# A change to a kernel

A Trainium2 kernel in raw Bass. Each change is traced through the code before it is run; then its result is given, and at the end why.

## The inputs

From the reference program:

~~~python
kernel_name = 'mk_adj_preln_d2_adj_r2_16781a'
_drawn_inputs = setup_inputs
def setup_inputs(seed: int=0):
    np.random.seed(seed)
    _w = jnp.asarray
    def _rec_inputs():
        import jax
        import jax.numpy as jnp
        _gk = jax.random.key(seed)
        x = -0.0002928 + 1 * jax.random.normal(jax.random.fold_in(_gk, 1), (4096, 256), jnp.float32)
        _a = jax.random.bernoulli(jax.random.fold_in(_gk, 2), 0.000976562, (4096, 4096))
        _af = _a.astype(jnp.float32)
        adj = _af
        return (x, adj)
    x, adj = _rec_inputs()
    def _L0_gnn_setup():
        import jax, jax.numpy as jnp
        import numpy as np
        N = 4096
        D_IN = 256
        D_OUT = 256
        NEG_BIG = -9000000000000000.0
        key = jax.random.key(seed)
        kx, ka, kw, kb, kn, ke = jax.random.split(key, 6)
        x = jax.random.normal(kx, (N, D_IN), dtype=jnp.float32)
        adj = (jax.random.uniform(ka, (N, N)) > 0.9).astype(jnp.float32)
        stdv = 1.0 / np.sqrt(D_OUT)
        weight = jax.random.uniform(kw, (D_IN, D_OUT), minval=-stdv, maxval=stdv, dtype=jnp.float32)
        bias = jax.random.uniform(kb, (D_OUT,), minval=-stdv, maxval=stdv, dtype=jnp.float32)
        node_w = jax.random.uniform(kn, (D_IN, 1), minval=-1.0, maxval=1.0, dtype=jnp.float32)
        stdv_e = 1.0 / np.sqrt(D_IN)
        edge_w = jax.random.uniform(ke, (D_IN, D_IN), minval=-stdv_e, maxval=stdv_e, dtype=jnp.float32)
        return {'x': x, 'adj': adj, 'weight': weight, 'bias': bias, 'node_w': node_w, 'edge_w': edge_w}
    _L0_gnn_all = _L0_gnn_setup()
    _L0_gnn_in = {k: v for k, v in _L0_gnn_all.items() if k in ('weight', 'bias', 'node_w', 'edge_w')}
    del _L0_gnn_all
    def _L1_gnn_setup():
        import jax, jax.numpy as jnp
        import numpy as np
        N = 4096
        DIN = 256
        DOUT = 256
        key = jax.random.key(seed)
        k1, k2, k3 = jax.random.split(key, 3)
        H_in = jax.random.normal(k1, (N, DIN), dtype=jnp.float32)
        u = jax.random.uniform(k2, (N, N), dtype=jnp.float32)
        upper = (u < 0.005).astype(jnp.float32)
        upper = jnp.triu(upper, k=1)
        A = upper + upper.T
        limit = np.sqrt(6.0 / (DIN + DOUT)).astype(np.float32)
        W = jax.random.uniform(k3, (DIN, DOUT), dtype=jnp.float32, minval=-limit, maxval=limit)
        return {'H_in': H_in, 'A': A, 'W': W}
    _L1_gnn_all = _L1_gnn_setup()
    _L1_gnn_in = {k: v for k, v in _L1_gnn_all.items() if k in ('W',)}
    del _L1_gnn_all
    return {'x': x, 'adj': adj, 'L0_gnn_weight': _L0_gnn_in['weight'], 'L0_gnn_bias': _L0_gnn_in['bias'], 'L0_gnn_node_w': _L0_gnn_in['node_w'], 'L0_gnn_edge_w': _L0_gnn_in['edge_w'], 'L1_gnn_W': _L1_gnn_in['W']}
def setup_inputs(seed=0):
    import zlib
    import numpy as np
    out = dict(_drawn_inputs(seed))
    spreads = {}
    factors = {'L0_gnn_weight': 8.0, 'L0_gnn_node_w': 8.0, 'L0_gnn_edge_w': 8.0}
    for name, (base, spread) in spreads.items():
        noise = np.random.default_rng([zlib.crc32(name.encode()), seed]).standard_normal(out[name].shape)
        drawn = base * np.exp(spread * noise) if base else spread * noise
        out[name] = jnp.asarray(drawn.astype(out[name].dtype))
    for name, factor in factors.items():
        out[name] = (out[name] * factor).astype(out[name].dtype)
    return out
~~~

## The kernel

This version passes the check below. Parts that the changes do not touch are left out, as marked.

~~~python
from contextlib import ExitStack
import concourse.bass as bass
from concourse import mybir
F32 = mybir.dt.float32
BF16 = mybir.dt.bfloat16
I32 = mybir.dt.int32
U32 = mybir.dt.uint32
ALU = mybir.AluOpType
ACT = mybir.ActivationFunctionType
AX = mybir.AxisListType
P = 128
N = 4096
D = 256
T = N // P
KC = D // P
SC = 512
NS = N // SC
NEG_BIG = -9000000000000000.0
EPS = 1e-5
RMAX = bass.bass_isa.ReduceOp.max
BLK = 256
NBLK = N // BLK
KD = 5
TOP = 16
L = TOP + 4 + 2
# ... lines 26 to 44 stand in the diff
        self.sem, self.per = sem, per
    def by(self, ins):
        return ins.then_inc(self.sem, 1)
    def wait(self, eng, t, k=None):
        eng.wait_ge(self.sem, t * self.per + (self.per if k is None else k))
def edge_path(nc, flag, x, adj, w0, bias, node_w, edge_w, w1, out, table0, table1):
# ... lines 51 to 53 left out
    t1_t = table1[0:N, :].rearrange("(t p) d -> p t d", p=P)
    out_t = out.rearrange("(t p) d -> t p d", p=P)
    ctx = ExitStack()
    with ctx:
        def sb(name, shape, dt=F32):
            return ctx.enter_context(nc.sbuf_tensor(name, shape, dt))
        def bank(name):
            return ctx.enter_context(nc.psum_tensor(name, [P, SC], F32))
        def sem(name):
            return ctx.enter_context(nc.semaphore(name))
        def sig(name, per=1):
            return Signal(sem(name), per)
        X = sb("X", [P, T, D])
        G = sb("G", [P, T, GW])
        A = sb("A", [P, ABUF, N])
        AH = A[:].bitcast(BF16).rearrange("p b (n two) -> p b n two", two=2)[:, :, :, 1]
        HJ = sb("HJ", [P, SLOTS, CH, D])
        W = sb("W", [P, T, TOP + 8])
        VAL = sb("VAL", [P, T, L])
        PEN = sb("PEN", [P, T, L])
        DEG = sb("DEG", [P, T])
        CUM = sb("CUM", [P, LB, LO])
        HALF = sb("HALF", [P, T])
        NEGC = sb("NEGC", [P, T])
        NBR = sb("NBR", [P, T, CH], U32)
        ROW = sb("ROW", [P, T])
        SQ = sb("SQ", [P, T, 2])
        NATT = sb("NATT", [P, T])
# ... lines 82 to 87 stand in the diff
        MZ = sb("MZ", [P, KC, GW])
        EW = sb("EW", [P, KC, D])
        EWT = sb("EWT", [P, KC, D])
        W0 = sb("W0", [P, KC, D])
        W1 = sb("W1", [P, KC, D])
        BIAS = sb("BIAS", [P, D])
# ... lines 94 to 98 left out
        ident = sb("ident", [P, P])
        below = sb("below", [P, P])
        epos = sb("epos", [P, P])
        ones = sb("ones", [P, P])
        POW = sb("POW", [P, NBLK, P], BF16)
        C2 = sb("C2", [P, 2, BLK])
        PT = sb("PT", [P, BATCH, TOP + 2], U32)
# ... lines 106 to 109 left out
        DV = sb("DV", [P, BATCH, KD])
        PLC = sb("PLC", [P, BATCH, LO])
        LST = sb("LST", [P, LB, LC])
        DIST = sb("DIST", [P, 2, P])
        R = sb("R", [P, RING, P])
        RT = sb("RT", [P, RING, P])
# ... lines 116 to 118 left out
        prod = sb("prod", [P, 2, D])
        SD = sb("SD", [P, RING, KD])
        SO = sb("SO", [P, 2])
        SM = sb("SM", [P, 2, LO])
# ... lines 123 to 130 stand in the diff
        ZT = sb("ZT", [P, 2, KC, P])
# ... lines 132 to 150 stand in the diff
        c_pool, c_dve = sem("pool_constants"), sem("dve_constants")
        zero_in = sem("zero_rows_stored")
        ewt_ps, ewt_sb, m_ps, m_sb = (sem(n) for n in ("edge_w_turned", "edge_w_T_kept", "m_product", "m_kept"))
        stat0, aggr0 = sig("stats0"), sig("means0")
        ve0, sq0, rstd0, negm0 = (sig(n) for n in ("var0", "root0", "rstd0", "negmean0"))
        h0, xb, turned0, ht0, g_ps, g_sb = (sig(n) for n in ("h0", "x_plus_bias", "h0_turned", "h0T_kept", "g_product", "g_kept"))
# ... lines 157 to 163 stand in the diff
        match, jr, nbr, row, rtm = (sig(n) for n in ("match", "nbr_summed", "nbr", "edge_row", "edge_matrix"))
        gath = [sem(f"gathered{i}") for i in range(SLOTS)]
        gexp, score, scm, srow = sig("g_at_edges"), sig("scores", CH), sig("score_placed"), sig("scores_by_row")
        smask, smax, expd = sig("scores_masked", 2), sig("row_max"), sig("exponentials")
        inv, rscale = sig("row_inverse"), sig("row_scale")
        wt_ps, wedge, diag = sig("weights_at_edges"), sig("edge_weight"), sig("diagonals", CH)
        zt_ps, zt_sb, o_ps, x1, stat1, aggr1 = (sig(n) for n in ("z_product", "z_kept", "o_product", "x1", "stats1", "means1"))
        ve1, sq1, inv1, rd1, nm1 = (sig(n) for n in ("var1", "root1", "inverse1", "scale1", "negmean1"))
        h1 = sig("h1")
# ... lines 173 to 179 stand in the diff
        def late(i):
            a = EARLY + PER_I * i
            return range(a, min(a + PER_I, T)) if i >= 0 else range(0)
        @block.sync
        def _(sp):
# ... lines 185 to 200 left out
            for tab in (table0, table1):
                sp.dma_start(tab[N:N + 1, :], zrow[:]).then_inc(zero_in, 16)
            for i in range(NGRP):
                h0.wait(sp, (i + 1) * GRP - 1)
# ... lines 205 to 222 stand in the diff
            for s in stored:
                sp.wait_ge(s, 16 * (T // 2))
        @block.gpsimd
        def _(g):
            f = dict(allow_small_or_imprecise_dtypes=True)
            g.iota(col1[:], pattern=[[1, P]], base=1, channel_multiplier=0, **f).then_inc(c_pool, 1)
# ... lines 229 to 239 stand in the diff
            def gather(t, table, sems):
                for c in range(CH):
                    g.indirect_dma_start(out=HJ[:, t % SLOTS, c, :], out_offset=None, in_=table,
                                         in_offset=bass.IndirectOffsetOnAxis(ap=NBR[:, t, c:c + 1], axis=0)).then_inc(sems[t % SLOTS], 16)
            for t in range(T):
                nbr.wait(g, t)
                if t >= SLOTS:
                    zt_ps.wait(g, t - SLOTS)
                gather(t, table0, gath)
            g.wait_ge(stored1, 16 * len(GROUPS))
            for t in range(T):
                if t < SLOTS:
# ... lines 252 to 257 stand in the diff
        @block.vector
        def _(v):
            V = nc.vector
            V.memset(zrow[:], 0.0).then_inc(c_dve, 1)
            V.memset(ones_row[:], 1.0).then_inc(c_dve, 1)
            V.memset(ones[:], 1.0).then_inc(c_dve, 1)
            V.memset(SR[:, :, L:], NOWHERE).then_inc(c_dve, 1)
# ... lines 265 to 269 left out
            V.tensor_copy(EWT[:].rearrange("p c n -> p (c n)"), bZ[:]).then_inc(ewt_sb, 1)
            def v_stat(t):
                if t % GRP == 0:
                    v.wait_ge(in_x[t // GRP], 16)
                stat0.by(V.bn_stats(st[:, t % 2, :], X[:, t, :]))
                stat0.wait(v, t)
                aggr0.by(V.bn_aggr(MV[:, t, :], st[:, t % 2, :]))
# ... lines 277 to 283 stand in the diff
                turned0.wait(v, t)
                if t >= 4:
                    g_ps.wait(v, t - 4)
                ht0.by(V.tensor_copy(HT[:, t % 4].rearrange("p c n -> p (c n)"), bT[t % 2][:, 0:D]))
            def top(t):
                code.wait(v, t)
                top8.by(V.max(W[:, t, 0:8], bC[t % 2][:, 0:BLK]))
            def clear(t):
                top8.wait(v, t)
                cleared.by(V.match_replace(C2[:, t % 2, :], W[:, t, 0:8], bC[t % 2][:, 0:BLK], 0.0))
            def rest(t):
                cleared.wait(v, t)
                found.by(V.max(W[:, t, 8:16], C2[:, t % 2, :]))
            def decode(b):
                ts = slice(b * BATCH, (b + 1) * BATCH)
                ls = slice(b * BATCH % LB, b * BATCH % LB + BATCH)
                step = lambda k: dec.wait(v, b, k)
                WU = W[:, ts, :].bitcast(U32)
                found.wait(v, ts.stop - 1)
                dec.by(V.tensor_scalar(PT[:, :, 0:TOP], WU[:, :, 0:TOP], 0x7F800000, None, ALU.bitwise_and))
                step(1)
                dec.by(V.tensor_tensor(RES[:], W[:, ts, 0:TOP], PT[:, :, 0:TOP].bitcast(F32), ALU.subtract))
# ... lines 306 to 339 stand in the diff
                prefix.wait(v, b)
                place.by(V.tensor_tensor(PLC[:], CUM[:, ls, :], PFX.unsqueeze(2).broadcast_to([P, BATCH, LO]), ALU.add))
                half.wait(v, b)
                place.by(V.scalar_tensor_tensor(NEGC[:, ts], PFX, -1.0, HALF[:, ts], ALU.mult, ALU.subtract))
                place.wait(v, b, 1)
                place.by(V.tensor_tensor(LST[:, ls, L:L + LO], PLC[:], VAL[:, ts, KD:L], ALU.mult))
            def rows_matrix(t):
                dist.wait(v, t)
                if t >= RING:
                    wt_ps.wait(v, t - RING)
                rmat.by(V.tensor_scalar(R[:, t % RING, :], DIST[:, t % 2, :], HALF[:, t:t + 1], None, ALU.is_le))
            def matches(t):
                listed.wait(v, t)
                match.by(V.tensor_scalar(MAT[:, t % RING, :], PL[:, LO:2 * LO], par1[:], None, ALU.is_equal))
                row.by(V.tensor_copy(ROW[:, t:t + 1], PL[:, 2 * LO:]))
            def neighbours(t):
                match.wait(v, t)
                jr.by(V.tensor_tensor_reduce(out=tl[:], in0=PL[:, 0:LO], in1=MAT[:, t % RING, :], scale=1.0, scalar=0.0,
                                             op0=ALU.mult, op1=ALU.add, accum_out=js[:]))
            def last_neighbour(t):
                jr.wait(v, t)
                nbr.by(V.tensor_scalar(NBR[:, t, KD:CH], js[:], float(N), float(N), ALU.add, ALU.min))
            def edge_matrix(t, signal):
                row.wait(v, t)
                signal.by(V.tensor_scalar(RT[:, t % RING, :], col1[:], ROW[:, t:t + 1], None, ALU.is_equal))
# ... lines 365 to 382 left out
            def mask(t):
                if t >= 2:
                    expd.wait(v, t - 2)
                smask.by(V.tensor_tensor(SR[:, t % 2, 0:KD], PEN[:, t, 0:KD], SD[:, t % RING, :], ALU.subtract))
                srow.wait(v, t)
                smask.by(V.tensor_tensor(SR[:, t % 2, KD:L], PEN[:, t, KD:L], BR, ALU.subtract))
            def row_max(t):
                smask.wait(v, t)
                smax.by(V.tensor_reduce(MS[:, t % 2:t % 2 + 1], SR[:, t % 2, :], AX.X, ALU.min))
            def diagonal(t, k):
                if k == 0:
                    expd.wait(v, t)
                    if t >= 2:
                        zt_ps.wait(v, t - 2)
                diag.by(V.tensor_scalar(DG[:, t % 2, k, :], ident[:], EX[:, t % 2, k:k + 1], None, ALU.mult))
            def edge_weight(t):
                wt_ps.wait(v, t)
                wedge.by(V.tensor_tensor_reduce(out=tl[:], in0=WT, in1=MAT[:, t % RING, :], scale=1.0, scalar=0.0,
                                                op0=ALU.mult, op1=ALU.add, accum_out=WE[:, t % 2:t % 2 + 1]))
            def weighted_matrix(t):
# ... lines 403 to 412 stand in the diff
                if t % GRP == 0:
                    xb.wait(v, t // GRP)
                x1.by(V.scalar_tensor_tensor(X[:, t, :], bO[:, 0:D], rsn[:, t % 2:t % 2 + 1], X[:, t, :], ALU.mult, ALU.add))
            def stats1(t):
                x1.wait(v, t)
                stat1.by(V.bn_stats(st[:, t % 2, :], X[:, t, :]))
            def means1(t):
                stat1.wait(v, t)
                aggr1.by(V.bn_aggr(MV[:, t, :], st[:, t % 2, :]))
            def norm_a(i):
                a, b = GROUPS[i]
                aggr1.wait(v, b - 1)
                V.tensor_scalar_add(VE[:, 0:b - a, 0], MV[:, a:b, 1], EPS)
                ve1.by(V.tensor_scalar_add(VE[:, 0:b - a, 1], DEG[:, a:b], 1.0))
            def norm_b(i):
                a, b = GROUPS[i]
                sq1.wait(v, i)
                inv1.by(V.reciprocal(RT2[:, 0:b - a], RT2[:, 0:b - a]))
                inv1.wait(v, i)
                V.tensor_copy(DINV[:, a:b], RT2[:, 0:b - a, 1])
# ... lines 433 to 462 stand in the diff
                    V.reduce_max(zs[:, 0:1], G[:, :, D], AX.X).then_inc(z_top, 1)
                if i == ZTURN and k == 1:
                    v.wait_ge(z_row, 1)
                    V.reduce_max(zs[0:1, 1:2], ZROW, AX.X).then_inc(z_max, 1)
                if i == ZTURN and k == 2:
                    v.wait_ge(z_all, 1)
                    V.tensor_scalar_mul(zs[:, 2:3], ZALL, -1.0).then_inc(z_neg, 1)
            def node_scale(i, k):
                if i == ZTURN + 1 and k == 0:
                    v.wait_ge(z_sum, 1)
                    V.reciprocal(zs[:, 5:6], ZSUM).then_inc(z_inv, 1)
                if i == ZTURN + 1 and k == 1:
# ... lines 475 to 569 stand in the diff
        @block.scalar
        def _(a):
            S_ = nc.scalar
            def squares(t, j):
                if j == 0:
                    a.wait_ge(in_a[t % ABUF], 16 * (t // ABUF + 1))
                if 2 * t + j >= 1:
                    a.wait_ge(checked.sem, 2 * t + j)
                checked.by(S_.activation(junk[:], A[:, t % ABUF, j * (N // 2):(j + 1) * (N // 2)], ACT.Square, accum_out=SQ[:, t, j:j + 1]))
            def g_keep(t):
                g_ps.wait(a, t)
                a.wait_ge(stored0[t // GRP], 16)
                g_sb.by(S_.copy(G[:, t, :], bP[t % 2][:, 0:GW]))
            def distance(t):
                place.wait(a, t // BATCH, 2)
                if t >= 2:
                    rmat.wait(a, t - 2)
                dist.by(S_.activation(DIST[:, t % 2, :], epos[:], ACT.Abs, bias=NEGC[:, t:t + 1]))
            def exponent(t):
                smax.wait(a, t)
                if t >= 2:
# ... lines 591 to 597 stand in the diff
                    o_ps.wait(a, t - 2)
                zt_sb.by(S_.copy(ZT[:, t % 2].rearrange("p c n -> p (c n)"), bZ[:, 0:D]))
            def next_h(t):
                for n, (b, _) in enumerate(GROUPS):
# ... lines 602 to 660 stand in the diff
                if t >= 1:
                    n = t - 1
                    o1_ps.wait(a, n)
                    if n >= 2:
                        o_add.wait(a, n - 2)
                    o1_sb.by(S_.activation(Y2[:, n % 2, :], bP[n % 2][:, 0:D], ACT.Relu, scale=DINV[:, n:n + 1]))
        @block.tensor
        def _(pe):
            MM = nc.tensor.matmul
# ... lines 670 to 676 left out
            for k in range(KC):
                for d in range(KC):
                    mm = MM(bO[:, k * D:(k + 1) * D], EWT[:, d, k * P:(k + 1) * P], EWT[:, d, :], start=d == 0, stop=d == KC - 1)
# ... lines 680 to 683 left out
            def turn0(t):
                h0.wait(pe, t)
                if t >= 2:
                    ht0.wait(pe, t - 2)
                for c in range(KC):
                    mm = nc.tensor.transpose(bT[t % 2][:, c * P:(c + 1) * P], G[:, t, c * P:(c + 1) * P], ident[:])
                turned0.by(mm)
            def product0(t):
# ... lines 692 to 699 stand in the diff
            def codes(t):
                pe.wait_ge(in_a[t % ABUF], 16 * (t // ABUF + 1))
                if t >= 2:
                    cleared.wait(pe, t - 2)
                MM(bC[t % 2][:, 0:BLK], ones_row[:], iota_row[:], start=True, stop=False)
                for k in range(NBLK):
                    mm = MM(bC[t % 2][:, 0:BLK], POW[:, k, :], AH[:, t % ABUF, k * BLK:(k + 1) * BLK], start=False, stop=k == NBLK - 1)
# ... lines 707 to 718 stand in the diff
                place.wait(pe, t // BATCH)
                if t >= 1:
                    row.wait(pe, t - 1)
                    jr.wait(pe, t - 1)
# ... lines 723 to 741 left out
            def weighted(t):
# ... lines 743 to 745 left out
                for d in range(KC):
                    for c in range(CH):
                        mm = MM(bZ[:, d * P:(d + 1) * P], HJ[:, t % SLOTS, c, d * P:(d + 1) * P], DG[:, t % 2, c, :], start=c == 0, stop=c == CH - 1)
                zt_ps.by(mm)
            def attended(t):
                zt_sb.wait(pe, t)
                if t == 0:
# ... lines 753 to 819 stand in the diff
                    o1_sb.wait(pe, t - 2)
                for d in range(KC):
# ... lines 822 to 832 stand in the diff
    def done(self, ins):
        self.n += 1
        ins.then_inc(self.sem, 1)
# ... lines 836 to 840 left out
def general_path(nc, flag, x, adj, w0, bias, node_w, edge_w, w1, out, table):
# ... lines 842 to 844 left out
    with ExitStack() as ctx:
        def sb(name, shape, dt=F32):
            return ctx.enter_context(nc.sbuf_tensor("general_" + name, shape, dt))
        def ps(name):
            return ctx.enter_context(nc.psum_tensor("general_" + name, [P, SC], F32))
        def sem(name):
            return ctx.enter_context(nc.semaphore(name))
        X = sb("X", [P, T, D])
        QT = sb("QT", [P, KC, N])
        SUP = sb("SUP", [P, T, D])
        AT = sb("AT", [P, N])
        S = sb("S", [P, N])
        PT = sb("PT", [P, 2, SC])
        W0 = sb("W0", [P, KC, D])
        EW = sb("EW", [P, KC, D])
        W1 = sb("W1", [P, KC, D])
        NW = sb("NW", [P, KC])
        BIAS = sb("BIAS", [P, D])
        ident = sb("ident", [P, P])
# ... lines 864 to 869 left out
        NATT = sb("NATT", [P, T])
# ... lines 871 to 1109 left out
def build(nc, x, adj, w0, bias, node_w, edge_w, w1, out):
    with nc.sbuf_tensor("flag", [P, 1], I32) as flag:
        table0 = nc.dram_tensor("h0_rows", [N + 1, D], F32, kind="Internal").ap()
        table1 = nc.dram_tensor("h1_rows", [N + 1, D], F32, kind="Internal").ap()
# ... lines 1114 to 1131 left out
~~~

## The check

Each version is built for the chip and then run in the instruction-level simulator with its race detector on. The run must end, and the outputs must be finite and agree with the reference within bounds. A version can fail by a data race, a semaphore race, a deadlock, NaN or inf, wrong values, a read of memory that it has not written, or a refusal by the build. The simulator fills memory that was never written with NaN and refuses most reads of bytes that still belong to an earlier tile.

## Change 1, to the kernel above

~~~diff
--- before.py
+++ after.py
@@ -26,19 +26,19 @@
 LO = L - KD
 LC = L + LO + 1
 NOWHERE = 1.0e15
-BATCH = 4
+BATCH = 2
 NB = T // BATCH
 LB = 16
 CH = KD + 1
-SLOTS = 5
+SLOTS = 6
 RING = 6
-LEAD = 5
+LEAD = 3
 ABUF = 3
 GRP = 8
 GROUPS = [(0, 8), (8, 16), (16, 24), (24, 30), (30, 32)]
 GW = D + 1
-EARLY = 16
-PER_I = 4
+EARLY = 8
+PER_I = 6
 ZTURN = 4
 class Signal:
     def __init__(self, sem, per=1):
@@ -82,6 +82,8 @@
         MV = sb("MV", [P, T, 2])
         VE = sb("VE", [P, GRP, 2])
         RT2 = sb("RT2", [P, GRP, 2])
+        VE0 = sb("VE0", [P, T // GRP, GRP])
+        SQ0 = sb("SQ0", [P, T // GRP, GRP])
         RSTD = sb("RSTD", [P, T])
         NEGM = sb("NEGM", [P, T])
         DINV = sb("DINV", [P, T])
@@ -123,8 +125,8 @@
         SR = sb("SR", [P, 2, L + 1])
         MS = sb("MS", [P, 2])
         EX = sb("EX", [P, 2, L + 1])
-        es = sb("es", [P, 2])
-        rs = sb("rs", [P, 2])
+        es = sb("es", [P, 4])
+        rs = sb("rs", [P, 4])
         rsn = sb("rsn", [P, 2])
         WE = sb("WE", [P, 2])
         DG = sb("DG", [P, 2, CH, P])
@@ -132,19 +134,18 @@
         st = sb("st", [P, 2, 6])
         HT = DG[:].rearrange("p s c n -> p (s c n)")[:, 0:4 * KC * P].rearrange("p (s c n) -> p s c n", s=4, c=KC)
         junk = sb("junk", [P, N // 2], BF16)
-        Y2 = sb("Y2", [P, 2, D])
-        OT = sb("OT", [P, 2, D])
+        YD, YS, Y2 = prod, C2, junk[:].bitcast(F32).rearrange("p (b d) -> p b d", b=4)[:, 0:2, :]
+        OT = junk[:].bitcast(F32).rearrange("p (b d) -> p b d", b=4)[:, 2:4, :]
         zs = sb("zs", [P, 8])
-        badm = sb("badm", [P, T])
-        badn = sb("badn", [P, T])
+        badm, badn = DIST[:, 0, 0:T], DIST[:, 1, 0:T]
         bC = [bank("code0"), bank("code1")]
         bL, bG, bB, bW, bZ, bO = (bank(n) for n in ("lists", "g_rows", "by_row", "at_edges", "z", "o"))
         PL = bL[:, 0:2 * LO + 1]
         BR = bB[:, 0:LO]
         WT = bW[:, 0:LO]
-        PFX = bO[:, 256:256 + BATCH]
+        PFX = bL[:, 256:256 + BATCH]
         ZROW, ZALL, ZSUM = bO[0:1, 0:P], bO[:, 264:265], bO[:, 272:273]
-        bT, bP = (bZ, bW), (bO, bB)
+        bT, bP, bY = (bZ, bW), (bO, bB), (bG, bL)
         in_e, in_n, in_w = sem("edge_w_in"), sem("node_w_and_bias_in"), sem("weights_in")
         in_x = [sem(f"x_in{i}") for i in range(T // GRP)]
         in_a = [sem(f"adj_in{i}") for i in range(ABUF)]
@@ -157,7 +158,7 @@
         stored0 = [sem(f"table0_stored{i}") for i in range(T // GRP)]
         z_top, z_row, z_max, z_all, z_neg, z_exp, z_sum, z_inv, z_att = (sem(f"node_{n}") for n in ("row_max", "max_turned", "max", "max_spread", "max_negated", "exp", "sum", "inverse", "attention"))
         code, top8, cleared, found, checked = sig("coded"), sig("top8"), sig("top8_cleared"), sig("found"), sig("squares_summed", 2)
-        dec = Signal(sem("decoded"), 16)
+        dec = Signal(sem("decoded"), 12 + BATCH)
         count, nbrd, half = sig("counted"), sig("nbr_direct"), sig("half")
         prefix, place = sig("prefix"), Signal(sem("placed"), 3)
         dist, rmat, listed = sig("distance"), sig("rows_matrix"), sig("listed")
@@ -173,7 +174,7 @@
         stored1 = sem("table1_stored")
         end_d, end_p = sem("flag_dve"), sem("flag_pool")
         g1 = [sem(f"gathered_again{i}") for i in range(SLOTS)]
-        rt1, y_ps, y_sb, o1_ps, o1_sb, o_add = (sig(n) for n in ("edge_matrix1", "y_product", "y_kept", "o1_product", "o1_kept", "o1_added"))
+        rt1, ysum, yd, turned1, y_ps, y_sb, o1_ps, o1_sb, o_add = (sig(n) for n in ("edge_matrix1", "direct_summed", "y_summed", "y_turned", "y_product", "y_kept", "o1_product", "o1_kept", "o1_added"))
         stored = [sem(f"out_stored{i}") for i in range(2)]
         NGRP = T // GRP
         block = ctx.enter_context(nc.Block())
@@ -205,18 +206,8 @@
                 sp.dma_start(t0_t[:, i * GRP:(i + 1) * GRP, :], G[:, i * GRP:(i + 1) * GRP, 0:D]).then_inc(stored0[i], 16)
             for dst, src in ((W0, w0), (W1, w1)):
                 sp.dma_start(dst[:], src.rearrange("(c p) n -> p c n", p=P)).then_inc(in_w, 16)
-            kept = 0
-            def keep1(i):
-                a, b = GROUPS[i]
-                h1.wait(sp, b - 1)
-                sp.dma_start(t1_t[:, a:b, :], G[:, a:b, 0:D]).then_inc(stored1, 16)
             for t in range(ABUF, T):
                 load(t)
-                if kept < len(GROUPS) and GROUPS[kept][1] + LEAD + ABUF + 8 < t:
-                    keep1(kept)
-                    kept += 1
-            for i in range(kept, len(GROUPS)):
-                keep1(i)
             for t in range(T):
                 o_add.wait(sp, t)
                 sp.dma_start(out_t[t], OT[:, t % 2, :]).then_inc(stored[t % 2], 16)
@@ -229,11 +220,6 @@
             g.iota(par1[:], pattern=[[0, 1]], base=1, channel_multiplier=1, **f).then_inc(c_pool, 1)
             g.iota(epos[:], pattern=[[1, P]], base=0, channel_multiplier=0, **f).then_inc(c_pool, 1)
             g.iota(iota_row[:], pattern=[[1, BLK]], base=0, channel_multiplier=0, **f).then_inc(c_pool, 1)
-            g.wait_ge(in_n, 32)
-            for i in range(NGRP):
-                gs = slice(i * GRP, (i + 1) * GRP)
-                h0.wait(g, (i + 1) * GRP - 1)
-                xb.by(g.tensor_tensor(X[:, gs, :], X[:, gs, :], BIAS[:].unsqueeze(1).broadcast_to([P, GRP, D]), ALU.add))
             g.wait_ge(zero_in, 32)
             for i in range(NGRP):
                 g.wait_ge(stored0[i], 16)
@@ -252,6 +238,7 @@
                     zt_ps.wait(g, T - SLOTS + t)
                 else:
                     y_ps.wait(g, t - SLOTS)
+                    ysum.wait(g, t - SLOTS)
                 gather(t, table1, g1)
             g.wait_ge(end_d, 5)
             g.partition_all_reduce(zs[:, 7:8], zs[:, 6:7], P, RMAX).then_inc(end_p, 1)
@@ -277,7 +264,7 @@
             def roots0(i):
                 gs = slice(i * GRP, (i + 1) * GRP)
                 sq0.wait(v, i)
-                rstd0.by(V.reciprocal(RSTD[:, gs], RT2[:, :, 0]))
+                rstd0.by(V.reciprocal(RSTD[:, gs], SQ0[:, i, :]))
                 rstd0.wait(v, i)
                 negm0.by(V.scalar_tensor_tensor(NEGM[:, gs], MV[:, gs, 0], -1.0, RSTD[:, gs], ALU.mult, ALU.mult))
             def keep_ht(t):
@@ -306,34 +293,33 @@
                 step(2)
                 for j in range(BATCH):
                     dec.by(V.max(W[:, b * BATCH + j, TOP:TOP + 8], RES[:, j, :]))
-                step(6)
+                step(2 + BATCH)
                 dec.by(V.tensor_scalar(PT[:, :, TOP:], WU[:, :, TOP:TOP + 2], 0x7F800000, None, ALU.bitwise_and))
-                step(7)
+                step(3 + BATCH)
                 dec.by(V.tensor_tensor(W[:, ts, TOP + 4:L], W[:, ts, TOP:TOP + 2], PT[:, :, TOP:].bitcast(F32), ALU.subtract))
-                step(8)
+                step(4 + BATCH)
                 dec.by(V.tensor_copy(WI[:], W[:, ts, 0:L]))
                 dec.by(V.tensor_scalar(EI[:], WU[:, :, 0:L], 15, 0xFF00, ALU.logical_shift_right, ALU.bitwise_and))
                 dec.by(V.tensor_scalar(VAL[:, ts, :], W[:, ts, 0:L], float(BLK), None, ALU.is_ge))
-                step(9)
+                step(5 + BATCH)
                 dec.by(V.tensor_scalar(WN[:], WI[:], BLK - 1, None, ALU.bitwise_and))
-                step(11)
+                step(7 + BATCH)
                 dec.by(V.tensor_scalar(PEN[:, ts, :], VAL[:, ts, :], NEG_BIG, -NEG_BIG, ALU.mult, ALU.add))
                 if b >= LB // BATCH:
                     listed.wait(v, (b - LB // BATCH + 1) * BATCH - 1)
-                step(12)
+                step(8 + BATCH)
                 dec.by(V.scalar_tensor_tensor(LST[:, ls, 0:L], EI[:], -float(135 * BLK + N), WN[:], ALU.add, ALU.add))
                 dec.by(V.reduce_sum(DEG[:, ts], VAL[:, ts, :], AX.X))
-                step(14)
-                dec.by(V.tensor_tensor(DV[:], LST[:, ls, 0:KD], VAL[:, ts, 0:KD], ALU.mult))
                 for j in range(BATCH):
                     t = b * BATCH + j
                     ins = V.tensor_tensor_scan(CUM[:, t % LB, :], VAL[:, t, KD:L], VAL[:, t, KD:L], 0.0, ALU.add, ALU.bypass)
-                    if j == BATCH - 1:
-                        ins.then_inc(count.sem, 1)
-                step(16)
-                nbrd.by(V.tensor_scalar(NBR[:, ts, 0:KD], DV[:], float(N), float(N), ALU.add, ALU.min))
+                ins.then_inc(count.sem, 1)
+                step(10 + BATCH)
+                dec.by(V.tensor_tensor(DV[:], LST[:, ls, 0:KD], VAL[:, ts, 0:KD], ALU.mult))
                 count.wait(v, b)
                 half.by(V.tensor_scalar(HALF[:, ts], CUM[:, ls, LO - 1], 0.5, -0.5, ALU.mult, ALU.add))
+                step(12 + BATCH)
+                nbrd.by(V.tensor_scalar(NBR[:, ts, 0:KD], DV[:], float(N), float(N), ALU.add, ALU.min))
             def positions(b):
                 ts = slice(b * BATCH, (b + 1) * BATCH)
                 ls = slice(b * BATCH % LB, b * BATCH % LB + BATCH)
@@ -403,10 +389,11 @@
                 wedge.wait(v, t)
                 diag.by(V.tensor_scalar(DG[:, t % 2, KD, :], RT[:, t % RING, :], WE[:, t % 2:t % 2 + 1], None, ALU.mult))
             def inverse(t):
-                inv.by(V.reciprocal(rs[:, t % 2:t % 2 + 1], es[:, t % 2:t % 2 + 1]))
+                expd.wait(v, t)
+                inv.by(V.reciprocal(rs[:, t % 4:t % 4 + 1], es[:, t % 4:t % 4 + 1]))
             def row_scale(t):
                 inv.wait(v, t)
-                rscale.by(V.tensor_tensor(rsn[:, t % 2:t % 2 + 1], rs[:, t % 2:t % 2 + 1], NATT[:, t:t + 1], ALU.mult))
+                rscale.by(V.tensor_tensor(rsn[:, t % 2:t % 2 + 1], rs[:, t % 4:t % 4 + 1], NATT[:, t:t + 1], ALU.mult))
             def attended(t):
                 o_ps.wait(v, t)
                 rscale.wait(v, t)
@@ -433,30 +420,38 @@
                 rd1.by(V.tensor_tensor(RSTD[:, a:b], RT2[:, 0:b - a, 0], RT2[:, 0:b - a, 1], ALU.mult))
                 rd1.wait(v, i)
                 nm1.by(V.scalar_tensor_tensor(NEGM[:, a:b], MV[:, a:b, 0], -1.0, RSTD[:, a:b], ALU.mult, ALU.mult))
+            def variance0(i):
+                aggr0.wait(v, (i + 1) * GRP - 1)
+                ve0.by(V.tensor_scalar_add(VE0[:, i, :], MV[:, i * GRP:(i + 1) * GRP, 1], EPS))
             for i in range(NGRP):
                 for t in range(i * GRP, (i + 1) * GRP):
                     v_stat(t)
-                aggr0.wait(v, (i + 1) * GRP - 1)
-                if i >= 1:
-                    sq0.wait(v, i - 1)
-                ve0.by(V.tensor_scalar_add(VE[:, :, 0], MV[:, i * GRP:(i + 1) * GRP, 1], EPS))
+                    if i >= 1 and t % GRP == 1:
+                        roots0(i - 1)
+                variance0(i)
                 if i == 0:
+                    v.wait_ge(m_ps, 1)
+                    V.tensor_copy(MZ[:, :, 0:D], bO[:].rearrange("p (c n) -> p c n", c=KC)).then_inc(m_sb, 1)
                     for k in range(NBLK):
                         ins = V.tensor_scalar(POW[:, k, :], ident[:], float(BLK << k), None, ALU.mult)
                     ins.then_inc(c_dve, 1)
-                    v.wait_ge(m_ps, 1)
-                    V.tensor_copy(MZ[:, :, 0:D], bO[:].rearrange("p (c n) -> p c n", c=KC)).then_inc(m_sb, 1)
-                roots0(i)
-            for t in range(EARLY):
+            roots0(NGRP - 1)
+            for n in range(LEAD):
+                top(n)
+                clear(n)
+                rest(n)
+                if n == BATCH - 1:
+                    decode(0)
+                    keep_ht(0)
+                    keep_ht(1)
+                    positions(0)
+            for t in range(2, EARLY):
                 keep_ht(t)
-                n = t * LEAD // EARLY
-                if (t + 1) * LEAD // EARLY > n:
-                    top(n)
-                    clear(n)
-                    rest(n)
-                    if n == BATCH - 1:
-                        decode(0)
-            positions(0)
+            def add_bias(i):
+                v.wait_ge(in_n, 32)
+                h0.wait(v, (i + 1) * GRP - 1)
+                xb.by(V.tensor_tensor(X[:, i * GRP:(i + 1) * GRP, :], X[:, i * GRP:(i + 1) * GRP, :],
+                                      BIAS[:].unsqueeze(1).broadcast_to([P, GRP, D]), ALU.add))
             def node_max(i, k):
                 if i == ZTURN and k == 0:
                     g_sb.wait(v, T - 1)
@@ -475,95 +470,109 @@
                     v.wait_ge(z_inv, 1)
                     V.tensor_scalar_mul(NATT[:], NATT[:], zs[:, 5:6]).then_inc(z_att, 1)
                     v.wait_ge(z_att, 1)
-            for i in range(T + 6):
-                f, u, w, c, z = i + LEAD < T, i < T, 0 <= i - 3 < T, 0 <= i - 4 < T, 0 <= i - 5 < T
+            for i in range(T + 7):
+                f, u, w, c, z = i + LEAD < T, i < T, 0 <= i - 3 < T, 0 <= i - 4 < T, 0 <= i - 6 < T
+                if u:
+                    rows_matrix(i)
+                node_max(i, 0)
+                if w:
+                    direct_score(i - 3, 0)
+                node_scale(i, 0)
+                if w:
+                    direct_score(i - 3, 1)
+                if c:
+                    mask(i - 4)
+                if w:
+                    direct_score(i - 3, 2)
+                if c:
+                    row_max(i - 4)
+                node_max(i, 1)
+                node_scale(i, 1)
+                if w:
+                    direct_score(i - 3, 3)
+                if u:
+                    matches(i)
+                if w:
+                    direct_score(i - 3, 4)
+                if u:
+                    neighbours(i)
+                node_max(i, 2)
+                if c:
+                    diagonal(i - 4, 0)
+                    diagonal(i - 4, 1)
+                if u:
+                    last_neighbour(i)
+                    edge_matrix(i, rtm)
+                if c:
+                    for k in range(2, KD):
+                        diagonal(i - 4, k)
+                    edge_weight(i - 4)
                 for t in late(i):
                     keep_ht(t)
-                node_max(i, 0)
-                if c:
-                    mask(i - 4)
-                node_scale(i, 0)
+                if i < NGRP:
+                    add_bias(i)
                 if f:
                     top(i + LEAD)
                 if c:
-                    row_max(i - 4)
-                if u:
-                    rows_matrix(i)
-                if w:
-                    direct_score(i - 3, 0)
-                    direct_score(i - 3, 1)
+                    weighted_matrix(i - 4)
+                    inverse(i - 4)
                 if f:
                     clear(i + LEAD)
-                node_max(i, 1)
-                node_scale(i, 1)
-                if c:
-                    for k in range(KD):
-                        diagonal(i - 4, k)
-                if w:
-                    direct_score(i - 3, 2)
-                    direct_score(i - 3, 3)
-                node_max(i, 2)
-                if c:
-                    edge_weight(i - 4)
-                    inverse(i - 4)
-                if f:
-                    rest(i + LEAD)
-                if c:
-                    weighted_matrix(i - 4)
-                if w:
-                    direct_score(i - 3, 4)
-                if u:
-                    matches(i)
                 if w:
                     edge_score(i - 3)
                 if z:
-                    row_scale(i - 5)
-                if u:
-                    neighbours(i)
+                    row_scale(i - 6)
+                    attended(i - 6)
                 if w:
                     place_score(i - 3)
-                if u:
-                    edge_matrix(i, rtm)
-                    last_neighbour(i)
+                if f:
+                    rest(i + LEAD)
                 if z:
-                    attended(i - 5)
+                    stats1(i - 6)
                 for n, (_, b) in enumerate(GROUPS):
-                    if b == i - 5:
+                    if b == i - 6:
                         norm_b(n)
                 if f and (i + LEAD) % BATCH == BATCH - 1:
                     decode((i + LEAD) // BATCH)
                 if z:
-                    stats1(i - 5)
+                    means1(i - 6)
+                for n, (_, b) in enumerate(GROUPS):
+                    if b == i - 5:
+                        norm_a(n)
                 if i % BATCH == BATCH - 1 and i + 1 < T:
                     positions((i + 1) // BATCH)
-                if z:
-                    means1(i - 5)
-                for n, (_, b) in enumerate(GROUPS):
-                    if b == i - 4:
-                        norm_a(n)
             checked.wait(v, T - 1)
-            V.tensor_reduce(badn[:], SQ[:], AX.X, ALU.add).then_inc(end_d, 1)
+            V.tensor_reduce(badn, SQ[:], AX.X, ALU.add).then_inc(end_d, 1)
             v.wait_ge(end_d, 1)
-            V.tensor_tensor(badm[:], badn[:], DEG[:], ALU.not_equal).then_inc(end_d, 1)
+            V.tensor_tensor(badm, badn, DEG[:], ALU.not_equal).then_inc(end_d, 1)
             v.wait_ge(end_d, 2)
-            V.tensor_tensor(badn[:], HALF[:], NEGC[:], ALU.subtract).then_inc(end_d, 1)
+            V.tensor_tensor(badn, HALF[:], NEGC[:], ALU.subtract).then_inc(end_d, 1)
             v.wait_ge(end_d, 3)
-            V.scalar_tensor_tensor(badn[:], badn[:], float(P - 1), badm[:], ALU.is_gt, ALU.max).then_inc(end_d, 1)
+            V.scalar_tensor_tensor(badn, badn, float(P - 1), badm, ALU.is_gt, ALU.max).then_inc(end_d, 1)
             v.wait_ge(end_d, 4)
-            V.reduce_max(zs[:, 6:7], badn[:], AX.X).then_inc(end_d, 1)
-            for t in range(T + 2):
+            V.reduce_max(zs[:, 6:7], badn, AX.X).then_inc(end_d, 1)
+            zt_ps.wait(v, T - 1)
+            for t in range(T + 3):
                 if t < T:
                     if t >= RING:
                         y_ps.wait(v, t - RING)
-                    else:
-                        zt_ps.wait(v, T - 1)
                     edge_matrix(t, rt1)
-                if t >= 2:
-                    n = t - 2
+                    v.wait_ge(g1[t % SLOTS], 16 * CH * (t // SLOTS + 1))
+                    if t >= 2:
+                        yd.wait(v, t - 2)
+                    ysum.by(V.tensor_reduce(YD[:, t % 2, :], HJ[:, t % SLOTS, 0:KD, :].rearrange("p k d -> p d k"), AX.X, ALU.add))
+                if 0 <= t - 3 < T:
+                    n = t - 3
                     o1_sb.wait(v, n)
                     if n >= 2:
                         v.wait_ge(stored[n % 2], 16 * (n // 2))
                     o_add.by(V.tensor_tensor(OT[:, n % 2, :], Y2[:, n % 2, :], X[:, n, :], ALU.add))
+                if t < T:
+                    ysum.wait(v, t)
+                    y_ps.wait(v, t)
+                    if t >= 2:
+                        turned1.wait(v, t - 2)
+                    yd.by(V.tensor_tensor(YS[:, t % 2, :], bY[t % 2][:, 0:D], YD[:, t % 2, :], ALU.add))
             v.wait_ge(end_p, 1)
             V.tensor_copy(flag[:], zs[:, 7:8]).then_inc(end_d, 1)
             v.wait_ge(end_d, 6)
@@ -591,7 +600,7 @@
                     inv.wait(a, t - 2)
                     diag.wait(a, t - 2)
                     wt_ps.wait(a, t - 2)
-                expd.by(S_.activation(EX[:, t % 2, :], SR[:, t % 2, :], ACT.Exp, bias=MS[:, t % 2:t % 2 + 1], scale=-1.0, accum_out=es[:, t % 2:t % 2 + 1]))
+                expd.by(S_.activation(EX[:, t % 2, :], SR[:, t % 2, :], ACT.Exp, bias=MS[:, t % 2:t % 2 + 1], scale=-1.0, accum_out=es[:, t % 4:t % 4 + 1]))
             def keep_z(t):
                 zt_ps.wait(a, t)
                 if t >= 2:
@@ -602,59 +611,69 @@
                     if b == t:
                         nm1.wait(a, n)
                 h1.by(S_.activation(G[:, t, 0:D], X[:, t, :], ACT.Relu, bias=NEGM[:, t:t + 1], scale=RSTD[:, t:t + 1]))
+                for b, e in GROUPS:
+                    if t == e - 1:
+                        h1.wait(a, t)
+                        a.dma_start(t1_t[:, b:e, :], G[:, b:e, 0:D]).then_inc(stored1, 16)
             for i in range(NGRP):
                 ve0.wait(a, i)
-                if i >= 1:
-                    rstd0.wait(a, i - 1)
-                sq0.by(S_.activation(RT2[:, :, 0], VE[:, :, 0], ACT.Sqrt))
+                sq0.by(S_.activation(SQ0[:, i, :], VE0[:, i, :], ACT.Sqrt))
                 negm0.wait(a, i)
                 for t in range(i * GRP, (i + 1) * GRP):
                     h0.by(S_.activation(G[:, t, 0:D], X[:, t, :], ACT.Relu, bias=NEGM[:, t:t + 1], scale=RSTD[:, t:t + 1]))
-            for t in range(EARLY):
+            for n in range(LEAD):
+                squares(n, 0)
+                squares(n, 1)
+                if n == 1:
+                    distance(0)
+                    for t in range(4):
+                        g_keep(t)
+            for t in range(4, EARLY):
                 g_keep(t)
-                n = t * 2 * LEAD // EARLY
-                if (t + 1) * 2 * LEAD // EARLY > n:
-                    squares(n // 2, n % 2)
-            distance(0)
             def node_exp(i):
                 if i == ZTURN:
                     a.wait_ge(z_neg, 1)
                     S_.activation(NATT[:], G[:, :, D], ACT.Exp, bias=zs[:, 2:3], accum_out=zs[:, 3:4]).then_inc(z_exp, 1)
             made = 0
             ready = 0
-            for i in range(T + 6):
+            for i in range(T + 7):
+                f = i + LEAD < T
+                if f and i >= 3:
+                    squares(i + LEAD, 0)
+                if 0 <= i - 4 < T:
+                    exponent(i - 4)
+                if 0 <= i - 5 < T:
+                    keep_z(i - 5)
                 for t in late(i):
                     g_keep(t)
-                if 0 <= i - 5 < T:
-                    keep_z(i - 5)
-                if 0 <= i - 4 < T:
-                    exponent(i - 4)
-                if i + LEAD < T:
+                node_exp(i)
+                if i + 1 < T and (i + 1) % BATCH > 0:
+                    distance(i + 1)
+                if f and i < 3:
                     squares(i + LEAD, 0)
-                if i + 1 < T:
-                    distance(i + 1)
-                node_exp(i)
-                if i + LEAD < T:
+                if f:
                     squares(i + LEAD, 1)
                 for _ in range(3 if i + LEAD >= T else 1):
                     if made < ready:
                         next_h(made)
                         made += 1
                 for n, (b, e) in enumerate(GROUPS):
-                    if e == i - 4:
+                    if e == i - 5:
                         while made < ready:
                             next_h(made)
                             made += 1
                         ve1.wait(a, n)
                         sq1.by(S_.activation(RT2[:, 0:e - b], VE[:, 0:e - b], ACT.Sqrt))
-                    if e == i - 5:
+                    if e == i - 6:
                         ready = e
+                if i + 1 < T and (i + 1) % BATCH == 0:
+                    distance(i + 1)
             while made < T:
                 next_h(made)
                 made += 1
             for t in range(T + 1):
                 if t < T:
-                    y_ps.wait(a, t)
+                    turned1.wait(a, t)
                     if t >= 2:
                         o1_ps.wait(a, t - 2)
                     y_sb.by(S_.copy(ZT[:, t % 2].rearrange("p c n -> p (c n)"), bT[t % 2][:, 0:D]))
@@ -692,8 +711,6 @@
                 ht0.wait(pe, t)
                 if t >= 2:
                     g_sb.wait(pe, t - 2)
-                if t == EARLY:
-                    place.wait(pe, 0, 2)
                 for c in range(KC):
                     mm = MM(bP[t % 2][:, 0:GW], HT[:, t % 4, c, :], MZ[:, c, :], start=c == 0, stop=c == KC - 1)
                 g_ps.by(mm)
@@ -707,12 +724,9 @@
                 code.by(mm)
             def prefixes(b):
                 count.wait(pe, b)
-                if b == 0:
-                    g_sb.wait(pe, EARLY - 1)
-                elif b == 1:
-                    g_sb.wait(pe, T - 1)
-                else:
-                    x1.wait(pe, b * BATCH - 6)
+                if b >= 1:
+                    row.wait(pe, b * BATCH - 1)
+                    jr.wait(pe, b * BATCH - 1)
                 prefix.by(MM(PFX, below[:], CUM[:, b * BATCH % LB:b * BATCH % LB + BATCH, LO - 1], start=True, stop=True))
             def to_edges(t):
                 rmat.wait(pe, t)
@@ -753,67 +767,65 @@
                     pe.wait_ge(z_inv, 1)
                 else:
                     x1.wait(pe, t - 1)
-                if (t + 5) % BATCH == 0 and t + 5 < T:
-                    place.wait(pe, (t + 5) // BATCH, 2)
                 for d in range(KC):
                     mm = MM(bO[:, 0:D], ZT[:, t % 2, d, :], W0[:, d, :], start=d == 0, stop=d == KC - 1)
                 o_ps.by(mm)
-            for t in range(EARLY + 1):
-                if t < EARLY:
-                    turn0(t)
-                if t >= 1:
-                    product0(t - 1)
-                n = t * LEAD // EARLY
-                if t < EARLY and (t + 1) * LEAD // EARLY > n:
-                    codes(n)
-            prefixes(0)
-            codes(LEAD)
-            pe.wait_ge(in_w, 32)
-            for i in range(T + 6):
+            for n in range(LEAD):
+                codes(n)
+                if n == BATCH - 1:
+                    turn0(0)
+                    turn0(1)
+                    product0(0)
+                    product0(1)
+                    prefixes(0)
+            for t in range(2, EARLY):
+                turn0(t)
+                product0(t)
+            for i in range(T + 7):
+                if 0 <= i - 5 < T:
+                    weighted(i - 5)
+                if i < T:
+                    to_edges(i)
                 for t in late(i):
                     turn0(t)
                     product0(t)
                 if i == ZTURN:
                     pe.wait_ge(z_top, 1)
-                    place.wait(pe, 1, 2)
                     MM(ZROW, zs[:, 0:1], ident[:], start=True, stop=True).then_inc(z_row, 1)
+                    pe.wait_ge(z_max, 1)
+                    MM(ZALL, ones[0:1, :], zs[0:1, 1:2], start=True, stop=True).then_inc(z_all, 1)
                 if i == ZTURN + 1:
                     pe.wait_ge(z_exp, 1)
                     MM(ZSUM, ones[:], zs[:, 3:4], start=True, stop=True).then_inc(z_sum, 1)
-                if i + 1 + LEAD < T:
-                    codes(i + 1 + LEAD)
                 if 0 <= i - 4 < T:
                     to_weights(i - 4)
                 if 0 <= i - 3 < T:
                     g_edges(i - 3)
+                if i + LEAD < T:
+                    codes(i + LEAD)
                 if i == ZTURN:
-                    pe.wait_ge(z_max, 1)
-                    MM(ZALL, ones[0:1, :], zs[0:1, 1:2], start=True, stop=True).then_inc(z_all, 1)
-                if i < T:
-                    to_edges(i)
+                    pe.wait_ge(in_w, 32)
                 if 0 <= i - 5 < T:
                     attended(i - 5)
-                if 0 <= i - 4 < T:
-                    weighted(i - 4)
                 if 0 <= i - 3 < T:
                     by_row(i - 3)
                 if i % BATCH == BATCH - 1 and i + 1 < T:
                     prefixes((i + 1) // BATCH)
             def gathered_sum(t):
                 s = t % SLOTS
+                if t >= 2:
+                    yd.wait(pe, t - 2)
+                MM(bY[t % 2][:, 0:D], ident[:], G[:, t, 0:D], start=True, stop=False)
                 pe.wait_ge(g1[s], 16 * CH * (t // SLOTS + 1))
                 rt1.wait(pe, t)
+                y_ps.by(MM(bY[t % 2][:, 0:D], RT[:, t % RING, :], HJ[:, s, KD, :], start=False, stop=True))
+            def turn1(t):
+                yd.wait(pe, t)
                 if t >= 2:
                     y_sb.wait(pe, t - 2)
-                else:
-                    zt_sb.wait(pe, T - 2 + t)
-                for d in range(KC):
-                    ds = slice(d * P, (d + 1) * P)
-                    MM(bT[t % 2][:, ds], G[:, t, ds], ident[:], start=True, stop=False)
-                    for c in range(KD):
-                        MM(bT[t % 2][:, ds], HJ[:, s, c, ds], ident[:], start=False, stop=False)
-                    mm = MM(bT[t % 2][:, ds], HJ[:, s, KD, ds], RT[:, t % RING, :], start=False, stop=True)
-                y_ps.by(mm)
+                for c in range(KC):
+                    mm = nc.tensor.transpose(bT[t % 2][:, c * P:(c + 1) * P], YS[:, t % 2, c * P:(c + 1) * P], ident[:])
+                turned1.by(mm)
             def convolved(t):
                 y_sb.wait(pe, t)
                 if t >= 2:
@@ -822,11 +834,13 @@
                     mm = MM(bP[t % 2][:, 0:D], ZT[:, t % 2, d, :], W1[:, d, :], start=d == 0, stop=d == KC - 1)
                 o1_ps.by(mm)
             h1.wait(pe, T - 1)
-            for t in range(T + 1):
+            for t in range(T + 2):
                 if t < T:
                     gathered_sum(t)
-                if t >= 1:
-                    convolved(t - 1)
+                if 0 <= t - 1 < T:
+                    turn1(t - 1)
+                if 0 <= t - 2 < T:
+                    convolved(t - 2)
 class Chain:
     def __init__(self, sem, per=0, base=0):
         self.sem, self.per, self.base, self.n = sem, per, base, 0
~~~

### Trace

1. Hunks in the diff's order.
 - Constants: BATCH 2, SLOTS 6, LEAD 3, EARLY 8, PER_I 6.
 - Tiles: VE0 and SQ0 new; es and rs four deep; YD=prod, YS=C2; Y2 and OT inside junk; badm and badn inside DIST; PFX moves from bO to bL; bY=(bG,bL).
 - dec period 12+BATCH; signals ysum, yd and turned1 added.
 - SP loses the table1 stores. Pool loses the bias add and gains `ysum.wait`.
 - DVE: decode renumbered, inverse/row_scale use %4, prologue and loop reordered, attended at i-6, final phase sums five neighbours.
 - ACT: reordered, stores table1 itself. PE: reordered, final phase sums and then transposes.

2. Decode counts with BATCH 2: mask 1, RES 2, two maxima 4, PT 5, subtract 6, WI/EI/VAL 7/8/9, WN 10, PEN 11, LST 12, DEG 13, DV 14. `step(5 + BATCH)`=7 covers WI, `step(7 + BATCH)`=9 covers VAL, `step(8 + BATCH)`=10 covers WN, `step(10 + BATCH)`=12 covers LST, and `step(12 + BATCH)`=14 covers DV. The period is 14, so the numbers agree for every b.

3. Does PFX in bL collide with PL (columns 0..34)? `prefixes(b)` waits `row` and `jr` at 2b-1; jr follows match, so all DVE reads of PL are over. `to_edges` waits the full `place` of t//2, which follows both PFX reads. The start flag clears has_written bits in the bank, but no group is open there.

4. Prologue. PE runs codes 0,1, turn0 0,1, product0 0,1, prefixes(0), codes(2). DVE runs top/clear/rest 0,1, decode(0), keep_ht 0,1, positions(0), then top(2). ACT runs distance(0) after place reaches 2, then g_keep 0..3. product0(2) needs ht0(2) after top(2), and codes(2) needs only cleared(0). No cycle. MZ is now copied before POW; the PE lines between the M product and `turn0` are left out, so a POW wait ahead of the m_ps increment cannot be checked. DVE's EWT copy already precedes both.

5. Late work: late(0)=8..13, late(1)=14..19, late(2)=20..25, late(3)=26..31, late(4) empty. Can PE stall in product0 for keep_ht while DVE stalls in edge_weight for `to_weights`, which PE issues later? edge_weight starts at i=4, when late is empty. At i=0..3 DVE needs only to_edges(i) first, which PE issues before late. Closed.

6. ZTURN, i=4. PE: to_edges(4), z_top, ZROW, z_max, ZALL, then to_weights(0). DVE: node_max 0 after rows_matrix(4), mask(0) on srow(0) from trip 3, node_max 1, matches(4), node_max 2, diagonal(0,0), edge_weight(0). Each demand precedes its blocker. ACT issues exponent(0) before node_exp. ZSUM follows z_exp, and attended(0) follows z_inv, so bO is free. DG over HT: z_top waited for g_sb(31), after product0(31).

7. Middle trip i=12. PE attended(7) waits x1(6), issued by DVE attended(6) at i=12. Before it DVE needs listed(12), wt_ps(8), code(15) and g_edges(9), all earlier in PE's trip. zt_sb(7) is ACT's early in the trip and needs weighted(7), first on PE. ACT's distance for even tiles stands after squares, and positions needs prefixes((i+1)//2), which needs jr(i) from this trip. Closed.

8. Buffers. es[t%4] is rewritten by exponent(t+4), behind inv(t+2). rs[t%4] is read at i=t+6 and rewritten by inverse(t+4) at t+8. rsn is written and read in one trip with rscale.wait. LST/CUM: batch 8 waits listed(1), the old occupants of slots 0,1.

9. Bias add on DVE: add_bias(i), i=0..3, waits in_n 32 and h0 of the group, so ACT's reads of X are complete. attended first touches X at i=6 with xb.wait. The Pool removal also drops its in_n and h0 waits; the stored0 waits still order table0 before gathers.

10. Norm groups: e=8 gives norm_a at i=13 and norm_b at 14; e=30 gives 35 and 36; e=32 gives 37 and 38, the last trip of range(39). ve1 of n+1 follows norm_b(n), so RT2 is free. ACT stores five groups after h1.wait; Pool waits 80 on stored1. The SLOTS waits for t<6 name zt_ps(26+t), whose slot differs from t, but stored1 implies h1(31), x1(31) and every zt_ps.

11. Final phase. gathered_sum(t) writes bY[t%2] behind yd(t-2); DVE reads it after y_ps(t), and YD after ysum(t). YS[t%2] waits turned1(t-2). HJ is released by y_ps and ysum both. PE order gathered_sum(t), turn1(t-1), convolved(t-2) against DVE's o1_sb(t-3) before yd(t): convolved(t-3) is in PE's trip t-1, needing only yd(t-2). Last: DVE ends at t=34 with n=31, PE at 33 with convolved(31). No cycle.
 The removed zt_sb waits guarded bZ; h1(31) implies x1(31), hence zt_sb(31).

12. Algebra: ident·G plus RTᵀ·HJ plus the summed five rows, then transposed, equals the old transposed product. The tensor_tensor has one PSUM input, within the PSUM page of the Trainium skill, which allows at most one.

13. Aliases. junk is 4096 bytes, four 1024-byte rows. DVE writes OT after checked(31); ACT's Y2 comes after o1_ps, itself behind DVE's yd. DIST's columns are written after rmat(31), which waited dist(31). prod and C2 are last touched by DVE scoring and `rest`.

14. Space. Growth: HJ 6144, VE0/SQ0 256, es/rs 16. Savings: Y2/OT 4096, badm/badn 256, batch tiles about 976. Net about +1088.
 Bytes: X 32768, G 32896, A 49152, HJ 36864 = 151680. W through NATT 11456, MV through DINV 1024, giving 164160. MZ, weights and BIAS 11272, giving 175432. Left-out row constants, inferred from use (zrow, iota_row, ones_row, col1, par1), 2308: 177740. ident through C2 8192: 185932. Batch tiles 976, LST 2560, DIST 1024, R/RT 6144: 196636. MAT/tl/js (inferred) 480, prod 2048, small score tiles 688, DG 6144, ZT 2048: 208044. st, junk, zs, flag 4180: 212224.
 The SBUF page of the Trainium skill gives 224-16, about 208 KiB, which is 212992. The estimate lands just under the limit, but depends on left-out shapes and on padding.

15. Weighing: no wait cycle, unordered access or wrong count emerged. The riskiest new access is PE's PFX write in the bank DVE reads for PL, closed by `jr.wait(pe, b * BATCH - 1)` with the row wait. The remaining doubt is the space total, which the printed lines do not put over. The forecast is a pass.

Verdict before the run: it passes the check (chance of passing: 80 in 100).

### Result

The version passed the check.

## Why change 1 passed

A near version failed with a data race:

~~~text
RaceCondition: Single-core race (core 0)
READ(DV) without proper synchronization with prior op WRITE(DV) which is DVE instruction #123, but this READ is only synchronized with DVE instructions through #122.
Prior Instruction I-1701 : DVE TensorTensor wait:S[decoded]>=12 out=[dt.float32@DV_set:[[10, 128], [1, 10]]] in=[dt.float32@LST_set:[[640, 128], [40, 2], [1, 5]], dt.float32@VAL_set:[[704, 128], [22, 2], [1, 5]]] op=AluOpType.mult  update:S[decoded]++1
[cut]
~~~

From that version to this one:

~~~diff
--- before.py
+++ after.py
@@ -159,5 +159,5 @@
         z_top, z_row, z_max, z_all, z_neg, z_exp, z_sum, z_inv, z_att = (sem(f"node_{n}") for n in ("row_max", "max_turned", "max", "max_spread", "max_negated", "exp", "sum", "inverse", "attention"))
         code, top8, cleared, found, checked = sig("coded"), sig("top8"), sig("top8_cleared"), sig("found"), sig("squares_summed", 2)
-        dec = Signal(sem("decoded"), 11 + BATCH)
+        dec = Signal(sem("decoded"), 12 + BATCH)
         count, nbrd, half = sig("counted"), sig("nbr_direct"), sig("half")
         prefix, place = sig("prefix"), Signal(sem("placed"), 3)
@@ -319,5 +319,5 @@
                 count.wait(v, b)
                 half.by(V.tensor_scalar(HALF[:, ts], CUM[:, ls, LO - 1], 0.5, -0.5, ALU.mult, ALU.add))
-                step(11 + BATCH)
+                step(12 + BATCH)
                 nbrd.by(V.tensor_scalar(NBR[:, ts, 0:KD], DV[:], float(N), float(N), ALU.add, ALU.min))
             def positions(b):
~~~

With BATCH = 2 each `decode` adds 14 to `decoded`: AND 1, RES 2, two maxima 3 and 4, PT 5, subtract 6, WI 7, EI 8, VAL 9, WN 10, PEN 11, LST 12, DEG 13, DV 14. `Signal(sem("decoded"), 12 + BATCH)` matches that period, and `step(12 + BATCH)` makes the NBR write wait for the DV product.

The near version had 11 + BATCH = 13 in both places. Its wait before `nbrd` was met by DEG. The message names this pair: the prior op is the DV multiply, "wait:S[decoded]>=12", DVE instruction #123, while the read of DV is ordered only through #122. `count.wait(v, b)` does not help, because the scans that feed it are issued before the multiply.

The short period would also make every decode wait of batch b short by b counts. That part is not run separately, since the checker stopped at DV.

The rule comes from the message and from the Vector engine page: queue order on DVE does not make a read after write safe. The page adds that one intervening DVE op removed the stale read it measured, and `half` stands between these two, so the DV pair alone may not go wrong on a chip. With the short period, adjacent pairs such as PT and RES in batch 1 also lose their wait.

The trace in hindsight. Step 2 decided it: its recount of 14 increments and `step(12 + BATCH)` is what the near version breaks. Three "only" claims are false, none affecting the result. Step 4, "codes(2) needs only cleared(0)": it also waits `in_a`. Step 5, "DVE needs only to_edges(i)": `rows_matrix` also waits `dist`. Step 11, "needing only yd(t-2)": PE's trip t-1 also waits `rt1`, the gather and `y_sb`. Step 14's total rests on inferred row constants, batch tiles and MAT/tl/js. Step 13's claim on `prod` and step 4's POW remark rest on left-out lines. The pass settles that the build fits the tiles and that the simulator run meets no deadlock; the exact byte total stays unconfirmed.

To carry over. When a batch size or op order changes inside a block that counts increments on one semaphore, recount every increment and compare both the period and each step with the operand it must cover, same-engine reads included.
